# A change to a kernel

A Trainium2 kernel in raw Bass. Each change is traced through the code before it is run; then its result is given, and at the end why.

## The inputs

From the reference program:

~~~python
kernel_name = 'mk_seq_preln_d1_jaxref_r8_dc0886'
_drawn_inputs = setup_inputs
def setup_inputs(seed: int=0):
    np.random.seed(seed)
    _w = jnp.asarray
    def _L0_attn_setup():
        import jax, jax.numpy as jnp
        import numpy as np
        B, L, D = (2, 256, 128)
        H, HD = (16, 64)
        LD = 32
        key = jax.random.key(seed)
        ks = jax.random.split(key, 6)
        s = lambda fan_in: 1.0 / np.sqrt(fan_in)
        x_bld = jax.random.normal(ks[0], (B, L, D), dtype=jnp.float32)
        Wq = jax.random.normal(ks[1], (D, H, HD), dtype=jnp.float32) * s(D)
        Wkv_down = jax.random.normal(ks[2], (D, LD), dtype=jnp.float32) * s(D)
        Wk_up = jax.random.normal(ks[3], (LD, H, HD), dtype=jnp.float32) * s(LD)
        Wv_up = jax.random.normal(ks[4], (LD, H, HD), dtype=jnp.float32) * s(LD)
        Wout = jax.random.normal(ks[5], (H, HD, D), dtype=jnp.float32) * s(H * HD)
        return {'x_bld': x_bld, 'Wq': Wq, 'Wkv_down': Wkv_down, 'Wk_up': Wk_up, 'Wv_up': Wv_up, 'Wout': Wout}
    _L0_attn_in = _L0_attn_setup()
    def _L0_ffn_setup():
        import jax, jax.numpy as jnp
        import numpy as np
        TEMPERATURE = 0.5
        CAPACITY_FACTOR = 1.25
        TOP_K = 1
        key = jax.random.key(seed)
        ks = jax.random.split(key, 5)
        B, S, D, H, E = (4, 256, 128, 256, 8)
        s = 0.02
        return {'x': jax.random.normal(ks[0], (B, S, D), jnp.float32), 'gate_w': jax.random.normal(ks[1], (E, D), jnp.float32) * s, 'gate_b': jnp.zeros((E,), jnp.float32), 'rms_w': jnp.ones((E,), jnp.float32), 'w1': jax.random.normal(ks[2], (E, D, H), jnp.float32) * s, 'b1': jnp.zeros((E, H), jnp.float32), 'w2': jax.random.normal(ks[3], (E, H, D), jnp.float32) * s, 'b2': jnp.zeros((E, D), jnp.float32)}
    _L0_ffn_in = _L0_ffn_setup()
    _d = {'L0_attn_x_bld': _L0_attn_in['x_bld'], 'L0_attn_Wq': _L0_attn_in['Wq'], 'L0_attn_Wkv_down': _L0_attn_in['Wkv_down'], 'L0_attn_Wk_up': _L0_attn_in['Wk_up'], 'L0_attn_Wv_up': _L0_attn_in['Wv_up'], 'L0_attn_Wout': _L0_attn_in['Wout'], 'L0_ffn_gate_w': _L0_ffn_in['gate_w'], 'L0_ffn_gate_b': _L0_ffn_in['gate_b'], 'L0_ffn_rms_w': _L0_ffn_in['rms_w'], 'L0_ffn_w1': _L0_ffn_in['w1'], 'L0_ffn_b1': _L0_ffn_in['b1'], 'L0_ffn_w2': _L0_ffn_in['w2'], 'L0_ffn_b2': _L0_ffn_in['b2']}
    _x0 = _d['L0_attn_x_bld']
    _d['L0_attn_x_bld'] = jax.random.normal(jax.random.fold_in(jax.random.key(seed), 1), (32, 256, 128), dtype=_x0.dtype)
    del _x0
    return _d
def setup_inputs(seed=0):
    import zlib
    import numpy as np
    out = dict(_drawn_inputs(seed))
    spreads = {'L0_ffn_gate_b': (0.0, 0.1),
     'L0_ffn_rms_w': (1.0, 0.2),
     'L0_ffn_b1': (0.0, 0.1),
     'L0_ffn_b2': (0.0, 0.1)}
    factors = {}
    for name, (base, spread) in spreads.items():
        noise = np.random.default_rng([zlib.crc32(name.encode()), seed]).standard_normal(out[name].shape)
        drawn = base * np.exp(spread * noise) if base else spread * noise
        out[name] = jnp.asarray(drawn.astype(out[name].dtype))
    for name, factor in factors.items():
        out[name] = (out[name] * factor).astype(out[name].dtype)
    return out
~~~

## The kernel

This version passes the check below. Parts that the changes do not touch are left out, as marked.

~~~python
import concourse.bass as bass
from concourse import mybir
from contextlib import ExitStack
def preln_block(nc, x, Wq, Wkv, Wk_up, Wv_up, Wout, gate_w, gate_b, rms_w, w1, b1, w2, b2, out):
    F32, F32R, BF16 = mybir.dt.float32, mybir.dt.float32r, mybir.dt.bfloat16
    ALU, ACT, AX = mybir.AluOpType, mybir.ActivationFunctionType, mybir.AxisListType
    B, L, D = x.shape
    _, H, HD = Wq.shape
    C = Wkv.shape[1]
    E, _, FH = w1.shape
    P = 128
    G = P // C
    NG = H // G
    QT = L // P
    NT = B * QT
    NBUF = 3
    PR = 6
    HC = E * FH // P
# ... lines 19 to 25 left out
    KS = 3 * C
# ... lines 27 to 31 left out
    with keep:
        def sem(name):
            return keep.enter_context(nc.semaphore(name))
        def sb(name, shape, dt=F32):
            return keep.enter_context(nc.sbuf_tensor(name, shape, dt))
# ... lines 37 to 41 left out
        ident = sb("ident", [P, P])
        neg_ident = sb("neg_ident", [P, P], F32R)
        w1_raw = sb("w1_raw", [P, E, FH])
        w2_raw = sb("w2_raw", [P, HC, D])
        banks = [keep.enter_context(nc.psum_tensor(f"bank{i}", [P, 512], F32)) for i in range(2)]
        SA = keep.enter_context(nc.psum_tensor("scores_q", [P, 3, 512], F32))
        SB_ = keep.enter_context(nc.psum_tensor("scores_k", [P, 3, 512], F32))
        Qs = [sb(f"Qstack{i}", [P, H, L], F32R) for i in range(NBUF)]
        Ls = [sb(f"Lstack{i}", [P, L], F32R) for i in range(NBUF)]
        Ln = [sb(f"latent{i}", [P, QT, C], F32) for i in range(NBUF)]
        Pr = [sb(f"probs{i}", [P, PG + G * P], F32) for i in range(PR)]
        xn = sb("xn", [P, QT, D], F32)
        xnT = sb("xnT", [P, L], F32)
        xT_hi = sb("xT_hi", [P, L], F32R)
        xT_lo = sb("xT_lo", [P, L], F32R)
        q_hi = sb("q_hi", [P, NG, L], F32R)
        q_lo = sb("q_lo", [P, NG, L], F32R)
        qmax = sb("qmax", [P, H, QT], F32)
        m_hi = sb("m_hi", [H * QT, P], F32R)
        m_lo = sb("m_lo", [H * QT, P], F32R)
# ... lines 62 to 66 left out
        wk_sb = Pr[1][0:C, 0:H * HD]
        wv_sb = Pr[2][0:C, 0:H * HD]
        wo_sb = Pr[3][:, 0:H * HD].rearrange("p (g o) -> p g o", o=D)
        wqT = Pr[4][:, 0:H * HD].rearrange("p (g d) -> p g d", d=D)
# ... lines 71 to 77 stand in the diff
        mask = sb("mask", [P, L])
        one_t = sb("one_t", [P, NG, C], F32)
        neg_half = sb("neg_half", [P, SQ], F32)
        x_in = [sem(f"x_in{i}") for i in range(5)]
        wq_in, wk_in, wo_in, lat_in, ffn_in = sem("wq_in"), sem("wk_in"), sem("wo_in"), sem("lat_in"), sem("ffn_in")
        consts, zeroed = sem("consts"), sem("zeroed")
        ones_set, selects_begun = sem("ones_set"), sem("selects_begun")
        k_zeroed, wT_ready, wT_copied, v_copied = sem("k_zeroed"), sem("wT_ready"), sem("wT_copied"), sem("v_copied")
        A_ready, A_copied, vo_ready, vo_copied = sem("A_ready"), sem("A_copied"), sem("vo_ready"), sem("vo_copied")
        var_ready, rstd_done = sem("var_ready"), sem("rstd_done")
        maxima_begun = sem("maxima_begun")
        stats_done, aggr_done = sem("stats_done"), sem("aggr_done")
# ... lines 90 to 95 stand in the diff
        m_stacked = [sem(f"m_stacked{i}") for i in range(NBUF)]
        scores_ready, max_done = sem("scores_ready"), sem("max_done")
        mT_ready, mhi_done, m_done = sem("mT_ready"), sem("mhi_done"), sem("m_done")
        scoresT_ready, exp_done, masked, summed = sem("scoresT_ready"), sem("exp_done"), sem("masked"), sem("summed")
        o_ready, o_copied, d_ready, rden_done = sem("o_ready"), sem("o_copied"), sem("d_ready"), sem("rden_done")
        on_done, out_ready, x1_done, stats2_done = sem("on_done"), sem("out_ready"), sem("x1_done"), sem("stats2_done")
# ... lines 102 to 109 left out
        def columns(t, k):
            return t[:, 2 * k:2 * k + 2, :].rearrange("p a q -> p (a q)")
# ... lines 112 to 115 left out
        def later(b, k):
            return not isinstance(b, int) or b >= k
        def turn(r, u, k):
            return r + (u + k) // NBUF, (u + k) % NBUF
# ... lines 120 to 129 left out
        b1_rows = sb("b1_rows", [HC, P], F32)
        b1_col = sb("b1_col", [P, HC], F32)
        gw = sb("gw", [E, D], F32)
        gw_parts = sb("gw_parts", [P, 2, E], F32R)
        gate_rows = sb("gate_rows", [1, 2, E], F32)
        b2_rows = sb("b2_rows", [E, D], F32)
        ones = sb("ones", [E, P], F32)
        gate_bc = sb("gate_bc", [P, 2, E], F32)
        zero_col, gelu_of_zero = sb("zero_col", [P, 1]), sb("gelu_of_zero", [P, 1])
        b2_col = sb("b2_col", [D, 1], F32)
# ... lines 140 to 149 left out
        z = sb("z", [P, CT, E], F32)
        ez = sb("ez", [P, CT, E], F32)
        zmax = sb("zmax", [P, CT], F32)
# ... lines 153 to 159 stand in the diff
        b1_in, gw_in, b2_in = sem("b1_in"), sem("gw_in"), sem("b2_in")
        small_ready, gwh_done, small_done, w_hi_done, w_lo_done = [sem(n_) for n_ in
            ("small_ready", "gwh_done", "small_done", "w_hi_done", "w_lo_done")]
        st2 = sb("st2", [P, CT, 6], F32)
        st2_done, aggrs_begun = sem("st2_done"), sem("aggrs_begun")
        fv = sem("fv")
        var_done, rstd2_done, xn2_done, xT2_ready, xhi_done, xlo_done = [sem(n_) for n_ in
            ("var_done", "rstd2_done", "xn2_done", "xT2_ready", "xhi_done", "xlo_done")]
        lg_ready, ms_done, rms_done, z_done, ez_done, norm_done = [sem(n_) for n_ in
            ("lg_ready", "ms_done", "rms_done", "z_done", "ez_done", "norm_done")]
        up_ready, hhi_done, hid_done, hlo_done, down_done = [sem(n_) for n_ in
# ... lines 171 to 181 left out
        def after(c, k):
            return not isinstance(c, int) or c >= k
        with nc.Block() as block:
            @block.sync
            def _(sp):
                sp.dma_start(X[:, 0:FIRST, :], x_tiles[:, 0:FIRST, :]).then_inc(x_in[0], 16)
                sp.dma_start(wq_sb, Wq.rearrange("d h k -> d (h k)")).then_inc(wq_in, 16)
                sp.dma_start(wk_sb, Wk_up.rearrange("c h k -> c (h k)")).then_inc(wk_in, 16)
                sp.dma_start(wv_sb, Wv_up.rearrange("c h k -> c (h k)")).then_inc(wk_in, 16)
                sp.dma_start(X[:, FIRST:SQ, :], x_tiles[:, FIRST:SQ, :]).then_inc(x_in[1], 16)
                sp.dma_start(wo_sb, Wout.rearrange("(g a) k o -> (a k) g o", a=2)).then_inc(wo_in, 16)
                for n in range(1, 4):
                    sp.dma_start(X[:, SQ * n:SQ * n + SQ, :], x_tiles[:, SQ * n:SQ * n + SQ, :]).then_inc(x_in[n + 1], 16)
                sp.dma_start(w1_raw[:, :, :], w1.rearrange("e d f -> d e f")).then_inc(ffn_in, 16)
                sp.dma_start(w2_raw[:, :, :], w2.rearrange("e (a p) d -> p (e a) d", p=P)).then_inc(ffn_in, 16)
                sp.dma_start(gw[:, :], gate_w).then_inc(gw_in, 16)
                sp.dma_start(gate_rows[:, 0, :], gate_b.rearrange("(o e) -> o e", o=1)).then_inc(gw_in, 16)
                sp.dma_start(gate_rows[:, 1, :], rms_w.rearrange("(o e) -> o e", o=1)).then_inc(gw_in, 16)
# ... lines 200 to 221 stand in the diff
                    sp.wait_ge(y_done, c + 1)
                    sp.dma_start(out_tiles[:, bass.ds(c * CT, CT), :], y[u][:, :, :]).then_inc(stored[u], 16)
                chunks(sp, chunk_step)
                for u in range(2):
                    sp.wait_ge(stored[u], 16 * (NC // 2))
            @block.gpsimd
            def _(pool):
                pool.memset(ident[:, :], 0.0).then_inc(zeroed, 1)
# ... lines 230 to 249 left out
                def low_xT(b):
                    pool.wait_ge(xT_copied, b + 1)
                    pool.tensor_tensor(xT_lo[:, :], xnT[:, :], xT_hi[:, :].bitcast(F32), ALU.subtract).then_inc(xT_lo_done, 1)
# ... lines 253 to 256 left out
                def mask_probs(b, t, u):
                    pool.wait_ge(exp_done, NG * b + t + 1)
                    pool.sem_inc(selects_begun, 1)
                    blocks = Pr[(NG * u + t) % PR][:, :].rearrange("p (n q) -> p n q", q=P)
                    for part in (blocks[:, 0:2 * G:2, :], blocks[:, 2 * G:3 * G, :]):
                        ins = pool.affine_select(out=part, in_=part, compare_op=ALU.is_ge, fill=0.0, base=0,
                                                 pattern=[[0, G], [1, P]], channel_multiplier=-1)
                    ins.then_inc(masked, 1)
# ... lines 265 to 269 left out
                def divide(b):
# ... lines 271 to 274 left out
                    pool.tensor_tensor(On[:, :, :], O[:, :, :], rdb[:, :, :], ALU.mult).then_inc(on_done, 1)
# ... lines 276 to 278 left out
                def gates(c):
                    pool.wait_ge(ms_done, c + 1)
                    pool.tensor_tensor(rms[:, :], ms[:, :], neg_half[:, 0:CT], ALU.pow).then_inc(rms_done, 1)
                    pool.wait_ge(z_done, c + 1)
                    pool.tensor_tensor(ez[:, :, :].rearrange("p j e -> p (j e)"), euler[:, :],
                                       z[:, :, :].rearrange("p j e -> p (j e)"), ALU.pow).then_inc(ez_done, 1)
# ... lines 285 to 297 stand in the diff
                    mask_probs(i, 3, u)
                    if isinstance(i, int) and i in (1, 2):
                        root(SQ * (i + 1), SQ, 4 * i + 3)
                batches(pool, step)
                divide(B - 1)
# ... lines 303 to 309 left out
            def _(act):
# ... lines 311 to 315 left out
                for s in range(2):
                    half = slice(HD * s, HD * s + HD)
                    act.activation(wkT[half, :, s, :], SB_[half, 2, 0:H // 2 * C].rearrange("p (g c) -> p g c", c=C),
                                   ACT.Copy).then_inc(wT_copied, 1)
                act.activation(wvT, SB_[:, 2, H // 2 * C:H * C].rearrange("p (g c) -> p g c", c=C), ACT.Copy).then_inc(v_copied, 1)
                def copy_A():
                    act.wait_ge(A_ready, 1)
                    act.activation(A_hi[:, :, :].rearrange("p h c -> p (h c)"), SA[:, 0, :], ACT.Copy, scale=float(HD) ** -0.5)
                    act.activation(A_full, SA[:, 0, :], ACT.Copy, scale=float(HD) ** -0.5).then_inc(A_copied, 1)
                def copy_vo():
                    act.wait_ge(vo_ready, 1)
                    for s in range(2):
                        ins = act.activation(Wvo[:, s::2, :], SB_[:, s, 0:NG // 2 * D].rearrange("p (t o) -> p t o", o=D), ACT.Copy)
# ... lines 329 to 354 stand in the diff
                        act.wait_ge(on_done, b)
                    act.activation(O[:, t, :], banks[int(t != 1)][:, 0:L], ACT.Copy).then_inc(o_copied, 1)
                def exps(b, t, u):
                    act.wait_ge(scoresT_ready, NG * b + t + 1)
                    if t >= 2 and later(b, 1):
                        act.wait_ge(d_ready, b)
                    if t < 2 and later(b, 2):
                        act.wait_ge(d_ready, b - 1)
                    bank = score_banks(b, t)
# ... lines 364 to 405 stand in the diff
                        if more and k == 10:
                            high_x(c + 1, 1 - u)
                        act.wait_ge(up_ready, HC * c + k + 1)
                        if k >= NH or after(c, 1):
                            act.wait_ge(down_done, HC * c + k + 1 - NH)
                        act.activation(h_hi[k % NH][:, :], up_banks[k % RU], ACT.Gelu,
                                       bias=b1_col[:, k:k + 1]).then_inc(hhi_done, 1)
                        act.activation(hid[k % NH][:, :], up_banks[k % RU], ACT.Gelu,
                                       bias=b1_col[:, k:k + 1]).then_inc(hid_done, 1)
                chunks(act, chunk_step)
            @block.vector
            def _(dve):
                dve.memset(wkT, 0.0).then_inc(k_zeroed, 1)
# ... lines 419 to 424 stand in the diff
                        ins = dve.bn_stats(stats[:, k, :], X[:, k, :])
                    ins.then_inc(stats_done, 1)
# ... lines 427 to 431 left out
                    dve.tensor_scalar(std[:, first:first + n], mv[:, first:first + n, 1], EPS, None,
                                      ALU.add).then_inc(var_ready, 1)
                def normalize(b):
                    if later(b, 1):
                        dve.wait_ge(xT_ready, b)
                    for s in range(QT):
                        n = bass.ds(b * QT + s, 1)
                        ins = dve.tensor_scalar(xn[:, s, :], X[:, n, :].rearrange("p o d -> p (o d)"),
# ... lines 440 to 454 stand in the diff
                            if a_ == 0:
                                part, late = bank[:, 0, j * P:j * P + P], mask[:, P:L]
                            else:
                                part, late = bank[:, a_, j % 2 * L:j % 2 * L + L], mask[:, :]
                            ins = dve.tensor_tensor_reduce(part, part, late, 1.0, MASKED, ALU.add, ALU.max,
                                                           qmax[:, G * t + j, min(a_, 1):min(a_, 1) + 1])
                        ins.then_inc(max_done, 1)
                def split_max(b, r, u):
                    dve.wait_ge(mT_ready, b + 1)
                    if later(b, 1):
                        rr, uu = turn(r, u, -1)
                        dve.wait_ge(m_stacked[uu], 32 * (rr + 1))
# ... lines 467 to 544 left out
                def finish(c, r, u):
# ... lines 546 to 549 left out
                    for k in range(CT):
                        n = bass.ds(c * CT + k, 1)
                        ins = dve.scalar_tensor_tensor(y[u][:, k, :], bank_y[:, k * D:k * D + D], norm[u][:, k:k + 1],
                                                       X[:, n, :].rearrange("p o d -> p (o d)"), ALU.mult, ALU.add)
                    ins.then_inc(y_done, 1)
                def low_weights(k):
                    dve.wait_ge(w_hi_done, k + 1)
                    raw, high, low = ((w1_raw, w1_hi, w1_lo), (w2_raw, w2_hi, w2_lo))[k]
# ... lines 558 to 588 stand in the diff
                normalize(2)
                dve.wait_ge(consts, 3)
                for t in range(NG):
                    maxima(0, t)
# ... lines 593 to 597 left out
                def step(i, r, u, ahead):
# ... lines 599 to 607 left out
                    if not ahead:
                        low_x(0, 0)
                        dve.wait_ge(small_done, 1)
# ... lines 611 to 621 stand in the diff
                        normalize_chunk(0, 0)
                    if ahead:
                        maxima(i + 1, 3)
                        split_max(i + 1, *turn(r, u, 1))
# ... lines 626 to 666 left out
            def _(pe):
# ... lines 668 to 683 left out
                def weights_vo():
                    pe.wait_ge(wo_in, 16)
                    pe.wait_ge(v_copied, 1)
                    for h in range(H):
                        g, s, t, j = h // 2, h % 2, h % G, h // G
                        rows = slice(HD * s, HD * s + HD)
                        ins = pe.matmul(SB_[C * j:C * j + C, s, t // 2 * D:t // 2 * D + D], wvT[rows, g, :], wo_sb[rows, g, :],
                                        start=True, stop=True)
                    ins.then_inc(vo_ready, 1)
# ... lines 693 to 721 stand in the diff
                    before = 2 if isinstance(b, int) and b == 0 else 1
                    for a_ in some:
                        if t >= before or later(b, 1):
                            pe.wait_ge(max_done, 3 * (NG * b + t - before) + a_ + 1)
                        if t == 0 and a_ == 0 and later(b, 1):
                            pe.wait_ge(m_done, b)
                        for j in range(G) if a_ == 0 else range(2 * a_ - 2, 2 * a_):
                            h = G * t + j
                            if a_ == 0:
                                ins = pe.matmul(bank[:, 0, j * P:j * P + P], Qs[u][0:KS, h, 0:P], Ls[u][0:KS, 0:P],
                                                start=True, stop=True)
                            else:
                                ins = pe.matmul(bank[:, a_, j % 2 * L:j % 2 * L + L], Qs[u][0:KS, h, P:L], Ls[u][0:KS, :],
                                                start=True, stop=True)
                        ins.then_inc(scores_ready, 1)
                def scores_T(b, t, u):
                    K = KS + 2
                    bank = score_banks(b, t)
                    for a_ in range(2):
                        h = G * t + 2 * a_
                        pe.matmul(bank[:, a_, :], Ls[u][0:K, 0:P], Qs[u][0:K, h:h + 2, :].rearrange("p h q -> p (h q)"),
                                  start=True, stop=True)
                    pe.matmul(bank[:, 2, :], Ls[u][0:K, P:L], Qs[u][0:K, G * t:G * t + G, P:L],
                              start=True, stop=True).then_inc(scoresT_ready, 1)
# ... lines 746 to 751 left out
                def weigh(b, t, u, bank):
                    pe.wait_ge(masked, NG * b + t + 1)
                    for s, j, p, q in parts(u, t):
                        ins = pe.matmul(bank[C * j:C * j + C, q], Ln[u][:, s, :], p, start=(s == 0), stop=(s == 1),
                                        skip_group_check=True)
                    ins.then_inc(o_ready, 1)
                def sums(b, u, bank):
                    for t in range(NG):
# ... lines 760 to 766 left out
                        else:
                            pe.wait_ge(masked, NG * b + t + 1)
                            for s, j, p, q in parts(u, t):
                                ins = pe.matmul(bank[C * j:C * j + C, q], one_t[:, t, :], p, start=False, stop=(s == 1),
                                                skip_group_check=True)
# ... lines 772 to 791 left out
                def logits(c, u):
                    pe.wait_ge(xlo_done, c + 1)
                    for k in range(CT):
# ... lines 795 to 798 left out
                        ins = pe.matmul(bank_x(c)[:, at:at + E], x_lo[u][:, tok], gw_parts[:, 0, :], start=False, stop=True,
                                        skip_group_check=True)
# ... lines 801 to 815 left out
                def turn_y(c):
# ... lines 817 to 819 left out
                    for j in range(CT):
                        ins = pe.transpose(bank_y[:, j * D:j * D + D], yT[:, j * P:j * P + P], ident[:, :])
                    ins.then_inc(yT_turned, 1)
                def turn_small():
# ... lines 824 to 837 stand in the diff
                pe.wait_ge(lat_lo_done, 1)
                queries(0, 1)
                pe.wait_ge(neg_ready, 1)
                queries_rest(0, 0)
                queries_rest(0, 1)
# ... lines 843 to 850 stand in the diff
                queries_rest(1, 0)
                queries_rest(1, 1)
# ... lines 853 to 935 stand in the diff
                batches(pe, step)
                pe.wait_ge(exp_done, NG * B)
                def chunk_step(c, r, u, more):
                    if not after(c, 1):
# ... lines 940 to 984 left out
~~~

## The check

Each version is built for the chip and then run in the instruction-level simulator with its race detector on. The run must end, and the outputs must be finite and agree with the reference within bounds. A version can fail by a data race, a semaphore race, a deadlock, NaN or inf, wrong values, a read of memory that it has not written, or a refusal by the build. The simulator fills memory that was never written with NaN and refuses most reads of bytes that still belong to an earlier tile. The race detector takes semaphore waits and drains, with what follows from them, as order. Queue order serves between TensorE's matmuls and transposes, except in the row-tile case below; on another engine it does not order a compute instruction's write after an earlier compute instruction's read, whatever the distance. It also counts as data races, when nothing orders them, two engines on one PSUM bank and 32-partition quadrant, reads included; two matmuls from different row tiles of one tiling mode into one bank and quadrant; and two Pool instructions in which different Q7 cores both read or both write the same 16 partitions, the cores being counted from each operand's start partition. A wait on an engine's compute instruction covers its earlier compute instructions. Most reads of SBUF or PSUM bytes last written under another tensor's name are refused, padding included.

## Change 1, to the kernel above

~~~diff
--- before.py
+++ after.py
@@ -71,7 +71,8 @@
         wkT = Pr[5][:, 0:H * C].rearrange("p (g s c) -> p g s c", s=2, c=C)
         wvT = Pr[5][:, H * C:H * C + H // 2 * C].rearrange("p (g c) -> p g c", c=C)
         wlat = sb("wlat", [P, C], F32)
-        wlat_hi, wlat_lo = sb("wlat_hi", [P, 3, C], F32R), sb("wlat_lo", [P, 3, C], F32R)
+        wlat_hi, wlat_lo = sb("wlat_hi", [P, KS], F32R), sb("wlat_lo", [P, KS], F32R)
+        less_high, both = sb("less_high", [P, KS], F32R), sb("both", [P, C], F32R)
         A_hi, A_lo = sb("A_hi", [P, H, C], F32R), sb("A_lo", [P, H, C], F32R)
         A_full = O[:, 0:H * C // L, :].rearrange("p t q -> p (t q)")
         Wvo = sb("Wvo", [P, NG, D], F32)
@@ -90,6 +91,7 @@
         xn_ready, xT_ready, xT_copied, xT_lo_done = sem("xn_ready"), sem("xT_ready"), sem("xT_copied"), sem("xT_lo_done")
         wlat_hi_done, wlat_done, A_lo_done = sem("wlat_hi_done"), sem("wlat_done"), sem("A_lo_done")
         lat_ready, lat_hi_done, lat_lo_done = sem("lat_ready"), sem("lat_hi_done"), sem("lat_lo_done")
+        lat_rest, select_zeroed, select_ready = sem("lat_rest"), sem("select_zeroed"), sem("select_ready")
         q_ready, q_hi_done, q_rest, q_lo_done = sem("q_ready"), sem("q_hi_done"), sem("q_rest"), sem("q_lo_done")
         neg_ready, rdb_in = sem("neg_ready"), sem("rdb_in")
         q_stacked = [[sem(f"q_stacked{i}_{t}") for t in range(NG)] for i in range(NBUF)]
@@ -153,7 +155,7 @@
         g = sb("g", [P, CT], F32)
         norm = [sb(f"norm{u}", [P, CT], F32) for u in range(2)]
         def bank_x(c):
-            return SB_[:, 0, :] if after(c, 1) else banks[0][:, :]
+            return SB_[:, 0, :] if after(c, 1) else banks[1][:, :]
         bank_y = SB_[:, 1, :]
         up_banks = [SB_[:, 2, :], SA[:, 0, :], SA[:, 1, :], SA[:, 2, :]]
         sum_banks = [banks[1], banks[0]]
@@ -200,22 +202,34 @@
                 sp.dma_start(b2_rows[:, :], b2).then_inc(b2_in, 16)
                 sp.dma_start(b1_rows[:, :], b1.rearrange("e (a p) -> (e a) p", p=P)).then_inc(b1_in, 16)
                 def stack_q(b, r, u):
-                    for k, src, done in ((0, q_hi, q_hi_done), (2, q_hi, q_hi_done), (1, q_lo, q_lo_done)):
-                        sp.wait_ge(done, 2 * b + 2)
-                        for t in range(NG):
-                            sp.dma_start(Qs[u][k * C:(k + 1) * C, G * t:G * t + G, :].bitcast(F32),
-                                         src[t * C:(t + 1) * C, :, :].bitcast(F32)).then_inc(q_stacked[u][t], 16)
+                    sp.wait_ge(q_hi_done, 2 * b + 2)
+                    for t in range(NG):
+                        sp.dma_start(Qs[u][0:2 * C, G * t:G * t + G, :].rearrange("p h q -> p (h q)").bitcast(F32),
+                                     q_hi[t * C:(t + 1) * C, :, :].rearrange("c j q -> c (j q)").bitcast(F32).unsqueeze(1).to_broadcast(
+                                         [C, 2, G * L])).then_inc(q_stacked[u][t], 16)
+                    sp.wait_ge(q_lo_done, 2 * b + 2)
+                    for t in range(NG):
+                        sp.dma_start(Qs[u][2 * C:KS, G * t:G * t + G, :].bitcast(F32),
+                                     q_lo[t * C:(t + 1) * C, :, :].bitcast(F32)).then_inc(q_stacked[u][t], 16)
+                def stack_m(b, r, u):
+                    sp.wait_ge(m_done, b + 1)
+                    for k, src in enumerate((m_hi, m_lo)):
+                        sp.dma_start(Qs[u][KS + k:KS + k + 1, :, :].rearrange("o h (s q) -> o (h s) q", q=P).bitcast(F32),
+                                     src[:, :].bitcast(F32)).then_inc(m_stacked[u], 16)
                 def spread_sums(b):
                     sp.wait_ge(rden_done, b + 1)
                     for t in range(NG):
                         sp.dma_start(rdb[:, t, :], rden[t::NG, :].unsqueeze(1).to_broadcast([P // NG, NG, L])).then_inc(rdb_in, 16)
                 stack_q(0, 0, 0)
                 stack_q(1, 0, 1)
+                stack_m(0, 0, 0)
                 def step(i, r, u, ahead):
                     if later(i, 1):
                         spread_sums(i - 1)
                     if ahead >= 2:
                         stack_q(i + 2, *turn(r, u, 2))
+                    if ahead:
+                        stack_m(i + 1, *turn(r, u, 1))
                 batches(sp, step)
                 spread_sums(B - 1)
                 def chunk_step(c, r, u, more):
@@ -285,13 +299,13 @@
                 def step(i, r, u, ahead):
                     if ahead == 1:
                         rsqrt_var(0, 0)
+                    if ahead >= 2:
+                        low_xT(i + 2)
                     mask_probs(i, 0, u)
-                    if ahead >= 2:
-                        low_xT(i + 2)
                     sum_probs(i, 0, u)
-                    mask_probs(i, 1, u)
                     if later(i, 1):
                         divide(i - 1)
+                    mask_probs(i, 1, u)
                     mask_probs(i, 2, u)
                     sum_probs(i, 1, u)
                     sum_probs(i, 2, u)
@@ -329,26 +343,29 @@
                     ins.then_inc(vo_copied, 1)
                 def copy_xT(b):
                     act.wait_ge(xT_ready, b + 1)
-                    act.activation(xT_hi[:, :], banks[0][:, 0:L], ACT.Copy)
-                    act.activation(xnT[:, :], banks[0][:, 0:L], ACT.Copy).then_inc(xT_copied, 1)
+                    act.activation(xT_hi[:, :], banks[1][:, 0:L], ACT.Copy)
+                    act.activation(xnT[:, :], banks[1][:, 0:L], ACT.Copy).then_inc(xT_copied, 1)
+                def copy_tokens(u):
+                    return act.activation(Ln[u][:, :, :].rearrange("p s c -> p (s c)"), banks[1][:, L:L + QT * C], ACT.Copy)
                 def high_latents(b, u):
                     act.wait_ge(lat_ready, b + 1)
-                    act.activation(Ls[u][0:KS, :], banks[0][0:KS, 0:L], ACT.Copy)
-                    act.activation(Ln[u][:, :, :].rearrange("p s c -> p (s c)"), banks[0][:, L:L + QT * C],
-                                   ACT.Copy).then_inc(lat_hi_done, 1)
-                def high_queries(b, before):
+                    ins = act.activation(Ls[u][0:KS, :], banks[1][0:KS, 0:L], ACT.Copy)
+                    if later(b, 1):
+                        ins = copy_tokens((u + NBUF - 1) % NBUF)
+                    ins.then_inc(lat_hi_done, 1)
+                def low_latents(b, u):
+                    act.wait_ge(lat_rest, b + 1)
+                    act.activation(Ls[u][0:2 * C, :], banks[1][0:2 * C, 0:L], ACT.Copy).then_inc(lat_lo_done, 1)
+                def stacks_gone(before):
                     if before is not None:
                         for t in range(NG):
-                            act.wait_ge(q_stacked[before[1]][t], 16 * 3 * (before[0] + 1))
-                    for dst, ready, done in ((q_hi, q_ready, q_hi_done), (q_lo, q_rest, q_lo_done)):
-                        for k in range(2):
-                            act.wait_ge(ready, 2 * b + k + 1)
-                            act.activation(columns(dst, k), banks[1 - k][:, :], ACT.Copy).then_inc(done, 1)
-                def stack_m(b, r, u):
-                    act.wait_ge(m_done, b + 1)
-                    for k, src in enumerate((m_hi, m_lo)):
-                        act.dma_start(Qs[u][KS + k:KS + k + 1, :, :].rearrange("o h (s q) -> o (h s) q", q=P).bitcast(F32),
-                                     src[:, :].bitcast(F32)).then_inc(m_stacked[u], 16)
+                            act.wait_ge(q_stacked[before[1]][t], 16 * 2 * (before[0] + 1))
+                def high_half(b, k):
+                    act.wait_ge(q_ready, 2 * b + k + 1)
+                    act.activation(columns(q_hi, k), banks[k][:, :], ACT.Copy).then_inc(q_hi_done, 1)
+                def low_half(b, k):
+                    act.wait_ge(q_rest, 2 * b + k + 1)
+                    act.activation(columns(q_lo, k), banks[k][:, :], ACT.Copy).then_inc(q_lo_done, 1)
                 def copy_o(b, t):
                     act.wait_ge(o_ready, NG * b + t + 1)
                     if later(b, 1):
@@ -364,42 +381,54 @@
                     act.activation(Pr[(NG * u + t) % PR][:, 0:PG], bank[:, :, :].rearrange("p a q -> p (a q)"), ACT.Exp).then_inc(exp_done, 1)
                 copy_xT(0)
                 high_latents(0, 0)
+                low_latents(0, 0)
                 copy_A()
-                high_queries(0, None)
+                high_half(0, 0)
+                high_half(0, 1)
+                low_half(0, 0)
+                low_half(0, 1)
                 copy_vo()
                 copy_xT(1)
                 high_latents(1, 1)
-                high_queries(1, (0, 0))
+                low_latents(1, 1)
+                stacks_gone((0, 0))
+                high_half(1, 0)
+                high_half(1, 1)
+                low_half(1, 0)
+                low_half(1, 1)
                 def high_x(c, u):
                     act.wait_ge(xT2_ready, c + 1)
                     act.activation(x_hi[u], bank_x(c), ACT.Copy).then_inc(xhi_done, 1)
-                stack_m(0, 0, 0)
                 def step(i, r, u, ahead):
+                    if ahead >= 2:
+                        copy_xT(i + 2)
                     exps(i, 0, u)
                     if ahead >= 2:
-                        copy_xT(i + 2)
-                    if ahead == 1:
+                        high_latents(i + 2, (u + 2) % NBUF)
+                        low_latents(i + 2, (u + 2) % NBUF)
+                        stacks_gone(turn(r, u, 1))
+                        high_half(i + 2, 0)
+                    elif ahead:
+                        act.wait_ge(lat_ready, B + 1)
+                        copy_tokens((u + 1) % NBUF).then_inc(lat_hi_done, 1)
                         act.wait_ge(ffn_in, 32)
                         act.activation(w1_hi, w1_raw[:, :, :], ACT.Copy).then_inc(w_hi_done, 1)
-                    if not ahead:
+                    else:
                         high_x(0, 0)
                     exps(i, 1, u)
-                    if ahead == 1:
+                    if ahead >= 2:
+                        high_half(i + 2, 1)
+                        low_half(i + 2, 0)
+                        low_half(i + 2, 1)
+                    elif ahead:
                         act.activation(w2_hi, w2_raw[:, :, :], ACT.Copy).then_inc(w_hi_done, 1)
                         act.wait_ge(small_done, 1)
-                    if ahead >= 2:
-                        high_latents(i + 2, (u + 2) % NBUF)
-                        high_queries(i + 2, turn(r, u, 1))
                     exps(i, 2, u)
-                    copy_o(i, 0)
-                    copy_o(i, 1)
                     exps(i, 3, u)
                     if not ahead:
                         act.activation(gelu_of_zero[:, :], zero_col[:, :], ACT.Gelu)
-                    if ahead:
-                        stack_m(i + 1, *turn(r, u, 1))
-                    copy_o(i, 2)
-                    copy_o(i, 3)
+                    for t in range(NG):
+                        copy_o(i, t)
                 batches(act, step)
                 def chunk_step(c, r, u, more):
                     for k in range(HC):
@@ -419,6 +448,7 @@
                 for u in range(NBUF):
                     ins = dve.memset(Ls[u][KS:P, :].bitcast(F32), -1.0)
                 ins.then_inc(ones_set, 1)
+                dve.memset(less_high[:, :].bitcast(F32), 0.0).then_inc(select_zeroed, 1)
                 def token_stats(piece, load, first, n):
                     dve.wait_ge(x_in[load], 16)
                     for k in range(first, first + n):
@@ -440,15 +470,11 @@
                                                 mv[:, n, 0:1].rearrange("p o d -> p (o d)"), rstd[:, n],
                                                 ALU.subtract, ALU.mult)
                     ins.then_inc(xn_ready, 1)
-                def low_latents(b, u):
-                    dve.wait_ge(lat_hi_done, b + 1)
-                    dve.tensor_tensor(Ls[u][2 * C:KS, :], banks[0][2 * C:KS, 0:L], Ls[u][2 * C:KS, :].bitcast(F32),
-                                      ALU.subtract).then_inc(lat_lo_done, 1)
-                def maxima(b, t, some=(0, 1, 2)):
+                def maxima(b, t):
                     bank = query_banks(b, t)
                     if t == 0 and later(b, 1):
                         dve.wait_ge(mT_ready, b)
-                    for a_ in some:
+                    for a_ in range(3):
                         dve.wait_ge(scores_ready, 3 * (NG * b + t) + a_ + 1)
                         dve.sem_inc(maxima_begun, 1)
                         for j in range(G) if a_ == 0 else range(2 * a_ - 2, 2 * a_):
@@ -558,31 +584,38 @@
                     dve.tensor_tensor(low, raw[:, :, :], high.bitcast(F32), ALU.subtract).then_inc(w_lo_done, 1)
                 def small_weights():
                     dve.wait_ge(small_ready, 1)
-                    dve.tensor_copy(gw_parts[:, 0, :], banks[0][:, HC:HC + E]).then_inc(gwh_done, 1)
+                    dve.wait_ge(lat_hi_done, B + 1)
+                    dve.tensor_copy(gw_parts[:, 0, :], banks[1][:, HC:HC + E]).then_inc(gwh_done, 1)
                     dve.wait_ge(gwh_done, 1)
-                    dve.tensor_tensor(gw_parts[:, 1, :], banks[0][:, HC:HC + E], gw_parts[:, 0, :].bitcast(F32), ALU.subtract)
-                    dve.tensor_copy(gate_bc[:, 0, :], banks[0][:, HC + E:HC + 2 * E])
-                    dve.tensor_scalar(gate_bc[:, 1, :], banks[0][:, HC + 2 * E:HC + 3 * E], 2.0, None, ALU.mult)
-                    dve.tensor_copy(b1_col[:, :], banks[0][:, 0:HC])
-                    dve.tensor_copy(b2_col[:, :], banks[0][:, D:D + 1]).then_inc(small_done, 1)
+                    dve.tensor_tensor(gw_parts[:, 1, :], banks[1][:, HC:HC + E], gw_parts[:, 0, :].bitcast(F32), ALU.subtract)
+                    dve.tensor_copy(gate_bc[:, 0, :], banks[1][:, HC + E:HC + 2 * E])
+                    dve.tensor_scalar(gate_bc[:, 1, :], banks[1][:, HC + 2 * E:HC + 3 * E], 2.0, None, ALU.mult)
+                    dve.tensor_copy(b1_col[:, :], banks[1][:, 0:HC])
+                    dve.tensor_copy(b2_col[:, :], banks[1][:, D:D + 1]).then_inc(small_done, 1)
                 dve.wait_ge(lat_in, 16)
-                thrice = wlat[:, :].unsqueeze(1).to_broadcast([P, 3, C])
-                dve.tensor_copy(wlat_hi[:, :, :], thrice).then_inc(wlat_hi_done, 1)
-                dve.wait_ge(wlat_hi_done, 1)
-                dve.tensor_tensor(wlat_lo[:, :, :], thrice, wlat_hi[:, :, :].bitcast(F32), ALU.subtract).then_inc(wlat_done, 1)
+                def twice(w):
+                    return w[:, 0:2 * C].rearrange("p (c r) -> p c r", r=2)
+                wlat2 = wlat[:, :].unsqueeze(2).to_broadcast([P, C, 2])
+                dve.tensor_copy(twice(wlat_hi), wlat2).then_inc(wlat_hi_done, 1)
+                dve.tensor_copy(wlat_hi[:, 2 * C:KS], wlat[:, :]).then_inc(wlat_hi_done, 1)
+                dve.wait_ge(wlat_hi_done, 2)
+                dve.tensor_tensor(twice(wlat_lo), wlat2, twice(wlat_hi).bitcast(F32), ALU.subtract).then_inc(wlat_done, 1)
+                dve.tensor_tensor(wlat_lo[:, 2 * C:KS], wlat[:, :], wlat_hi[:, 2 * C:KS].bitcast(F32),
+                                  ALU.subtract).then_inc(wlat_done, 1)
                 token_stats(0, 0, 0, FIRST)
                 dve.wait_ge(consts, 1)
                 dve.tensor_scalar(neg_ident[:, :], ident[:, :], -1.0, None, ALU.mult).then_inc(neg_ready, 1)
+                dve.wait_ge(select_zeroed, 1)
+                dve.tensor_scalar(twice(less_high)[:, :, 1], ident[:, 0:2 * C:2], -1.0, None, ALU.mult).then_inc(select_ready, 1)
+                dve.tensor_tensor(both[:, :], ident[:, 0:2 * C:2], ident[:, 1:2 * C:2], ALU.add).then_inc(select_ready, 1)
                 dve.wait_ge(rstd_done, 1)
                 normalize(0)
                 normalize(1)
-                low_latents(0, 0)
                 token_stats(1, 1, FIRST, SQ - FIRST)
                 dve.wait_ge(A_copied, 1)
                 dve.tensor_tensor(A_lo[:, :, :].rearrange("p h c -> p (h c)"), A_full,
                                   A_hi[:, :, :].rearrange("p h c -> p (h c)").bitcast(F32), ALU.subtract).then_inc(A_lo_done, 1)
                 token_stats(2, 2, SQ, SQ // 2)
-                low_latents(1, 1)
                 token_stats(3, 2, SQ + SQ // 2, SQ // 2)
                 token_stats(4, 3, 2 * SQ, SQ // 2)
                 dve.wait_ge(rstd_done, 2)
@@ -611,11 +644,7 @@
                         gate_in(0)
                         low_weights(0)
                     if ahead:
-                        maxima(i + 1, 2, (0,))
-                    if ahead >= 2:
-                        low_latents(i + 2, (u + 2) % NBUF)
-                    if ahead:
-                        maxima(i + 1, 2, (1, 2))
+                        maxima(i + 1, 2)
                     if ahead == 2:
                         chunk_stats(0, 0)
                     if ahead == 1:
@@ -693,29 +722,33 @@
                 def transpose_x(b):
                     pe.wait_ge(xn_ready, b + 1)
                     for s in range(QT):
-                        ins = pe.transpose(banks[0][:, s * P:s * P + P], xn[:, s, :], ident[:, :])
+                        ins = pe.transpose(banks[1][:, s * P:s * P + P], xn[:, s, :], ident[:, :])
                     ins.then_inc(xT_ready, 1)
-                def latents_by_token(b):
-                    pe.wait_ge(xT_copied, b + 1)
+                def latents_by_token(u):
                     for s in range(QT):
-                        pe.matmul(banks[0][:, L + s * C:L + s * C + C], xnT[:, s * P:s * P + P], wlat[:, :],
-                                  start=True, stop=True)
+                        ins = pe.matmul(banks[1][:, L + s * C:L + s * C + C], Ls[u][0:2 * C, s * P:s * P + P], both[0:2 * C, :],
+                                        start=True, stop=True)
+                    return ins
                 def latents(b):
                     pe.wait_ge(xT_lo_done, b + 1)
                     for m, (w, xs) in enumerate(((wlat_hi, xT_hi), (wlat_lo, xT_hi), (wlat_hi, xT_lo))):
-                        ins = pe.matmul(banks[0][0:KS, 0:L], w[:, :, :].rearrange("p k c -> p (k c)"), xs[:, :],
-                                        start=(m == 0), stop=(m == 2))
+                        ins = pe.matmul(banks[1][0:KS, 0:L], w[:, :], xs[:, :], start=(m == 0), stop=(m == 2),
+                                        skip_group_check=True)
                     ins.then_inc(lat_ready, 1)
+                def latents_rest(b, u):
+                    pe.wait_ge(lat_hi_done, b + 1)
+                    pe.matmul(banks[1][0:KS, 0:L], less_high[0:KS, :], Ls[u][0:KS, :], start=False, stop=True,
+                              skip_group_check=True).then_inc(lat_rest, 1)
                 def queries(b, k):
                     for t in range(2 * k, 2 * k + 2):
                         for m, (w, xs) in enumerate(((A_hi, xT_hi), (A_lo, xT_hi), (A_hi, xT_lo))):
-                            ins = pe.matmul(banks[1 - k][:, t % 2 * L:t % 2 * L + L],
+                            ins = pe.matmul(banks[k][:, t % 2 * L:t % 2 * L + L],
                                             w[:, G * t:G * t + G, :].rearrange("p h c -> p (h c)"), xs[:, :],
                                             start=(m == 0 and t % 2 == 0), stop=(m == 2), skip_group_check=True)
                     ins.then_inc(q_ready, 1)
                 def queries_rest(b, k):
                     pe.wait_ge(q_hi_done, 2 * b + k + 1)
-                    pe.matmul(banks[1 - k][:, :], neg_ident[:, :], columns(q_hi, k), start=False, stop=True,
+                    pe.matmul(banks[k][:, :], neg_ident[:, :], columns(q_hi, k), start=False, stop=True,
                               skip_group_check=True).then_inc(q_rest, 1)
                 def scores(b, t, u, some=(0, 1, 2)):
                     bank = query_banks(b, t)
@@ -824,14 +857,15 @@
                     pe.wait_ge(gw_in, 48)
                     pe.wait_ge(b2_in, 16)
                     pe.wait_ge(b1_in, 16)
-                    pe.transpose(banks[0][:, 0:HC], b1_rows[:, :], ident[0:HC, 0:HC])
-                    pe.transpose(banks[0][:, HC:HC + E], gw[:, :], ident[0:E, 0:E])
-                    pe.matmul(banks[0][:, HC + E:HC + 3 * E], ones[0:1, :], gate_rows[:, :, :].rearrange("o a e -> o (a e)"), start=True, stop=True)
-                    pe.matmul(banks[0][:, D:D + 1], b2_rows[:, :], ones[:, 0:1], start=True, stop=True).then_inc(small_ready, 1)
+                    pe.transpose(banks[1][:, 0:HC], b1_rows[:, :], ident[0:HC, 0:HC])
+                    pe.transpose(banks[1][:, HC:HC + E], gw[:, :], ident[0:E, 0:E])
+                    pe.matmul(banks[1][:, HC + E:HC + 3 * E], ones[0:1, :], gate_rows[:, :, :].rearrange("o a e -> o (a e)"), start=True, stop=True)
+                    pe.matmul(banks[1][:, D:D + 1], b2_rows[:, :], ones[:, 0:1], start=True, stop=True).then_inc(small_ready, 1)
                 transpose_x(0)
-                pe.wait_ge(wlat_done, 1)
-                latents_by_token(0)
+                pe.wait_ge(wlat_done, 2)
                 latents(0)
+                pe.wait_ge(select_ready, 2)
+                latents_rest(0, 0)
                 weights_A()
                 pe.wait_ge(A_lo_done, 1)
                 queries(0, 0)
@@ -843,8 +877,10 @@
                 weights_vo()
                 pe.wait_ge(q_lo_done, 2)
                 transpose_x(1)
-                latents_by_token(1)
+                pe.wait_ge(xT_copied, 2)
+                latents_by_token(0)
                 latents(1)
+                latents_rest(1, 1)
                 queries(1, 0)
                 pe.wait_ge(lat_lo_done, 2)
                 queries(1, 1)
@@ -853,83 +889,94 @@
                 pe.wait_ge(ones_set, 1)
                 pe.wait_ge(vo_copied, 1)
                 for t in range(NG):
-                    pe.wait_ge(q_stacked[0][t], 16 * 3)
+                    pe.wait_ge(q_stacked[0][t], 16 * 2)
                     scores(0, t, 0)
                 transpose_max(0)
                 pe.wait_ge(q_lo_done, 4)
-                pe.wait_ge(q_stacked[1][0], 16 * 3)
+                pe.wait_ge(q_stacked[1][0], 16 * 2)
                 scores(1, 0, 1)
-                def scores_of(b, t, r, u, some=(0, 1, 2)):
-                    pe.wait_ge(q_stacked[u][t], 16 * 3 * (r + 1))
-                    scores(b, t, u, some)
                 def step(i, r, u, ahead):
                     r1, u1 = turn(r, u, 1)
-                    pe.wait_ge(m_stacked[u], 32 * (r + 1))
+                    r2, u2 = turn(r, u, 2)
+                    if ahead:
+                        pe.wait_ge(q_stacked[u1][1], 16 * 2 * (r1 + 1))
+                        scores(i + 1, 1, u1, (0, 1))
                     if later(i, 1):
-                        pe.wait_ge(exp_done, NG * i - (0 if ahead else 1))
-                    scores_T(i, 0, u)
-                    if ahead:
-                        scores_of(i + 1, 1, r1, u1)
-                    if later(i, 1):
-                        pe.wait_ge(rden_done, i)
+                        pe.wait_ge(o_copied, NG * i)
                     if ahead >= 2:
                         transpose_x(i + 2)
                     elif ahead:
                         turn_small()
+                        latents_by_token(u1).then_inc(lat_ready, 1)
                     else:
                         transpose_chunk(0)
+                    pe.wait_ge(m_stacked[u], 32 * (r + 1))
+                    if later(i, 1):
+                        pe.wait_ge(exp_done, NG * i)
+                    scores_T(i, 0, u)
+                    if ahead:
+                        scores(i + 1, 1, u1, (2,))
+                    if ahead >= 2:
+                        pe.wait_ge(xT_copied, i + 3)
+                        latents_by_token(u1)
+                        if later(i, 1):
+                            pe.wait_ge(rden_done, i)
+                        pe.wait_ge(xT_lo_done, i + 3)
+                        queries(i + 2, 0)
+                        latents(i + 2)
                     pe.wait_ge(exp_done, NG * i + (1 if ahead else 0))
                     scores_T(i, 1, u)
-                    if ahead >= 2:
-                        latents_by_token(i + 2)
-                        scores_of(i + 1, 2, r1, u1, (0,))
-                        latents(i + 2)
+                    if ahead:
+                        pe.wait_ge(q_stacked[u1][2], 16 * 2 * (r1 + 1))
+                        scores(i + 1, 2, u1, (0,))
+                    if ahead >= 2:
+                        latents_rest(i + 2, u2)
+                    if ahead:
                         scores(i + 1, 2, u1, (1,))
-                        if later(i, 1):
-                            pe.wait_ge(o_copied, NG * i)
-                        queries(i + 2, 0)
-                        scores(i + 1, 2, u1, (2,))
+                    if ahead >= 2:
                         pe.wait_ge(lat_lo_done, i + 3)
                         queries(i + 2, 1)
-                        scores_of(i + 1, 3, r1, u1, (0,))
+                    if ahead:
+                        scores(i + 1, 2, u1, (2,))
+                    if ahead >= 2:
                         queries_rest(i + 2, 0)
-                        queries_rest(i + 2, 1)
-                    elif ahead:
-                        scores_of(i + 1, 2, r1, u1)
-                        scores_of(i + 1, 3, r1, u1, (0,))
-                    else:
+                    if ahead:
+                        pe.wait_ge(q_stacked[u1][3], 16 * 2 * (r1 + 1))
+                        scores(i + 1, 3, u1, (0,))
+                    if not ahead:
                         pe.wait_ge(small_done, 1)
                         logits(0, 0)
                     pe.wait_ge(exp_done, NG * i + (2 if ahead else 1))
                     scores_T(i, 2, u)
+                    if ahead >= 2:
+                        queries_rest(i + 2, 1)
                     if ahead:
                         scores(i + 1, 3, u1, (1, 2))
-                    if ahead >= 2:
-                        pe.wait_ge(q_lo_done, 2 * i + 5)
-                    else:
-                        pe.wait_ge(o_copied, NG * i)
-                    weigh(i, 0, u, banks[1])
-                    if ahead >= 2:
-                        pe.wait_ge(q_lo_done, 2 * i + 6)
-                    elif ahead:
-                        pe.wait_ge(small_done, 1)
-                    else:
-                        pe.wait_ge(ms_done, 1)
-                    weigh(i, 1, u, banks[0])
                     pe.wait_ge(exp_done, NG * i + (3 if ahead else 2))
                     scores_T(i, 3, u)
-                    pe.wait_ge(o_copied, NG * i + 2)
+                    if ahead >= 2:
+                        pe.wait_ge(q_lo_done, 2 * i + 6)
                     if later(i, 1):
                         project(i - 1, banks[0], (0,))
                     if ahead:
                         transpose_max(i + 1)
                     if later(i, 1):
                         project(i - 1, banks[0], (1,))
-                    if ahead >= 2:
-                        scores_of(i + 2, 0, *turn(r, u, 2))
-                    weigh(i, 2, u, banks[1])
+                    if ahead == 1:
+                        pe.wait_ge(small_done, 1)
+                        pe.wait_ge(lat_hi_done, B + 1)
+                    elif not ahead:
+                        pe.wait_ge(ms_done, 1)
+                    weigh(i, 0, u, banks[1])
                     if later(i, 1):
                         pe.wait_ge(x1_done, i)
+                    weigh(i, 1, u, banks[0])
+                    pe.wait_ge(o_copied, NG * i + 1)
+                    weigh(i, 2, u, banks[1])
+                    if ahead >= 2:
+                        pe.wait_ge(q_stacked[u2][0], 16 * 2 * (r2 + 1))
+                        scores(i + 2, 0, u2)
+                    pe.wait_ge(o_copied, NG * i + 2)
                     sums(i, u, banks[0])
                     pe.wait_ge(o_copied, NG * i + 3)
                     weigh(i, 3, u, banks[1])
~~~

### Trace

1. Hunks in order.
 - Tensors: `wlat_hi`/`wlat_lo` become [P, 96]; new `less_high`, `both`.
 - New semaphores `lat_rest`, `select_zeroed`, `select_ready`. `bank_x(0)` moves to banks[1].
 - SP: `stack_q` uses two DMAs per t; `stack_m` comes from ACT.
 - Pool: `low_xT` and `divide` move earlier.
 - ACT: x, latent and token copies read banks[1]; `low_latents` arrives; query halves use banks[k]; step reordered.
 - DVE: `low_latents` goes; selectors are built; `small_weights` reads banks[1].
 - PE: `latents_by_token` reads `Ls`; `latents_rest` is new; step reordered.

2. Values. C=32, KS=96, B=32. Do the latent rows still match the query rows? `twice(w)` puts weight c in columns 2c and 2c+1, with 64:96 a third copy. `latents` thus leaves the whole latent c in rows 2c, 2c+1 and 64+c. The first copy rounds all 96 into `Ls`. `twice(less_high)[:, :, 1]` gives less_high[2c, 2c+1] = -1, all else 0, so `latents_rest` subtracts the rounded row 2c from PSUM row 2c+1 only. The second copy of rows 0:64 leaves hi at 2c and lo at 2c+1. `Qs` rows 0:64 come from `[C, 2, G * L]`, so rows 2c and 2c+1 both hold q_hi[c]; rows 64:96 hold q_lo against hi. The three products are intact. The destination [64, 1024] against source [32, 2, 1024] has the form of `rdb[:, t, :]` against [32, 4, 256].

3. First writers. `less_high` is memset whole, then `dve.wait_ge(select_zeroed, 1)` precedes the strided write. `both` is written whole; both[2c, c] = both[2c+1, c] = 1, so `Ls` times `both` is hi+lo per token. PE waits `select_ready` 2. Both wlat splits increment twice and are awaited at 2. Operands are F32R on both sides.

4. Written bits in banks[1]. Does a start clear the latent partial before `latents_rest`? The Trainium skill's PSUM page says a starting matmul clears the bank's bits in its quadrants, not the data. Token matmuls come before `latents`; between `latents` and `latents_rest` only score banks are written. The bits of columns 0:256 stay set, so the subtraction accumulates. Token data at 256:320 survives.

5. Bank order at the start. `transpose_x(0)`, `latents(0)`, `latents_rest` use banks[1]; `queries(0, 1)` waits `lat_lo_done` 1. `transpose_x(1)` waits `q_lo_done` 2. Tokens of batch 0 wait `xT_copied` 2. ACT copies them in `high_latents(1, 1)` into Ln[(1+2)%3] = Ln[0]. `queries(1, 1)` waits `lat_lo_done` 2. Step 0's `transpose_x(2)` follows `q_lo_done` 4.

6. Middle trip, i=4, u=1. PE waits `o_copied` 16 before `transpose_x(6)` in banks[1], so `weigh(3, 3)` has been evacuated. Tokens read Ls[2], batch 5, and go to Ln[(0+2)%3] = Ln[2]. Ln[2]'s former readers, `weigh(2, ...)`, are behind ACT's earlier `o_ready` waits. banks[0] takes `queries(6, 0)` after `rden_done` 4. `project(3)` waits `q_lo_done` 14, which equals 2·6+2. `weigh(4, 0)` is past that too; `weigh(4, 1)` waits `x1_done` 4; `weigh(4, 2)` waits `o_copied` 17; `sums` waits 18.

7. Can ACT and PE block each other in that trip? ACT: `copy_xT`, exp 0, high then low latents, half 0, exp 1, half 1, low halves, exps 2 and 3, copies. PE issues transposes, scores_T 0, tokens, query 0, latents; then after exp 0, scores_T 1, `latents_rest`, query 1, `queries_rest` 0; after exp 1, scores_T 2 and `queries_rest` 1. `latents_rest` needs `high_latents`, which precedes exp 1. `queries_rest(6, 1)` needs `high_half(6, 1)`, which follows exp 1 and is not behind exp 2. No cycle.

8. Buffers reused under DMA. `stacks_gone` waits 32·(r+1) on the preceding slot: two DMAs of 16 each, agreeing with PE's `16 * 2`. Qs[u2] was last read by batch i-1's scores_T, ahead of `queries(i+2)` on PE and so of `q_hi_done`. `stack_m(i+1)` waits `m_done` after `transpose_max(i+1)`, past scores_T of i-2. SP's queue order, spread(i-1), stack_q(i+2), stack_m(i+1), asks for events in the order PE produces them.

9. xT buffers. `copy_xT(6)` overwrites xnT, which Pool reads in `low_xT(5)`. PE waited `xT_lo_done` 6 in the previous trip, before `transpose_x(6)`, so `xT_ready` carries that order. xT_lo is rewritten after `xT_copied`, hence after all PE reads.

10. Pool. `low_xT` now precedes `mask_probs(i, 0)`; its `xT_copied` comes from ACT's first action of the step, which needs no mask of batch i. `divide(i-1)` needs `rdb_in`, from `rden_done`, with no link to masks 1 to 3.

11. PE issues `scores(i+1, 1)` parts 0 and 1 ahead of scores_T. Its waits are `max_done` of (i+1, 0), `q_stacked`, and `lat_lo_done` met a step before. The bank choices are left out, but the per-part `max_done` wait still guards the query bank, and `exp_done` NG·i guards the score bank.

12. Another move: `x1_done` i is now awaited before `scores(i+2, 0)`, which formerly preceded it. If DVE took `maxima(i+2, 0)` before the residual of i-1, this would be a cycle. DVE's tail after `split_max` is left out; `project` and `transpose_max` are both issued beforehand, so nothing printed closes a cycle.

13. Last trips. At i=30, `turn_small` and token matmuls raise `lat_ready` to 33; ACT waits `B + 1` = 33, copies Ln for batch 31, and raises `lat_hi_done` to 33. DVE waits 33 before reading banks[1], so ACT and DVE never read it together. PE waits `small_done` and 33 before `weigh(30, 0)`. The removed `rden_done` wait matters for `project(29, banks[0])`: its input On follows divide, `rdb_in` and `rden_done`. `project`'s own wait is left out. At i=31, banks[1] holds chunk 0 after `o_copied` 124, and `ms_done` precedes `weigh(31, 0)`.

14. Growth is about 512 bytes per partition; the total cannot be formed.

15. No printed fault remains. The riskiest new access is the in-place subtraction in banks[1], closed by `pe.wait_ge(lat_hi_done, b + 1)` and the intact bits. The residual doubt is the unseen DVE order in step 12. Forecast: the check is passed.

Verdict before the run: it passes the check (chance of passing: 75 in 100).

### Result

The version passed the check.

## Why change 1 passed

A near version failed with a data race:

~~~text
PsumBankConflict: PSUM bank conflict (core 0): PE WRITE(bank1) and the earlier Activation READ(bank1) both use PSUM bank 1, partitions 0-31, and nothing orders them: the earlier instruction is Activation instruction #21 and engine PE is only synchronized with Activation instructions through #20.
Prior Instruction I-816 : ACT Activation out=[dt.float32@latent0_set:[[64, 128], [1, 64]]] in=[dt.float32@bank1_set+256:[[512, 128], [1, 64]], 0, 1, 0] func=ActivationFunctionType.Copy 
[cut]
~~~

From that version to this one:

~~~diff
--- before.py
+++ after.py
@@ -350,7 +350,8 @@
                 def high_latents(b, u):
                     act.wait_ge(lat_ready, b + 1)
-                    act.activation(Ls[u][0:KS, :], banks[1][0:KS, 0:L], ACT.Copy).then_inc(lat_hi_done, 1)
+                    ins = act.activation(Ls[u][0:KS, :], banks[1][0:KS, 0:L], ACT.Copy)
                     if later(b, 1):
-                        copy_tokens((u + NBUF - 1) % NBUF)
+                        ins = copy_tokens((u + NBUF - 1) % NBUF)
+                    ins.then_inc(lat_hi_done, 1)
                 def low_latents(b, u):
                     act.wait_ge(lat_rest, b + 1)
@@ -584,4 +585,5 @@
                 def small_weights():
                     dve.wait_ge(small_ready, 1)
+                    dve.wait_ge(lat_hi_done, B + 1)
                     dve.tensor_copy(gw_parts[:, 0, :], banks[1][:, HC:HC + E]).then_inc(gwh_done, 1)
                     dve.wait_ge(gwh_done, 1)
~~~

The easiest place to break is banks[1], where the latent product and the previous batch's tokens sit together. After `lat_ready`, ACT makes two reads: the `Ls[u][0:KS, :]` copy and, for later batches, `copy_tokens`. PE then writes the same bank in `latents_rest`, whose only guard is `pe.wait_ge(lat_hi_done, b + 1)`. That wait protects the second read only if the increment rides on it. This version does so: `ins` is reassigned to the `copy_tokens` result and `ins.then_inc(lat_hi_done, 1)` comes last.

The near version incremented on the first copy. Its message shows ACT #21, a Copy from `bank1_set+256` to `latent0_set`, with PE synchronized only through #20. That fits `copy_tokens(0)` inside `high_latents(1, 1)`; the PE write is likely `latents_rest(1, 1)`, since the message does not name it. Columns 256 onward and columns 0:256 differ, but the checker and the Trainium skill's PSUM page count conflicts by bank and 32-partition quadrant.

The line added in the second hunk, `dve.wait_ge(lat_hi_done, B + 1)`, keeps DVE's reads of banks[1] behind PE's token matmuls and ACT's token copy in the `ahead == 1` step. Increments total 32 plus 1, equal to B + 1. A run with only that line missing: not run.

On a chip. No chip run of this version is shown, and a pass in the simulator leaves that open.

The trace in hindsight. The outcome was right and the reasons nearly complete. Step 15 named the in-place subtraction in banks[1] and `pe.wait_ge(lat_hi_done, b + 1)`, but no step checked that the increment stands on the token copy rather than on the `Ls` copy, which is what decides the case. Step 13 closed the matching ACT and DVE pair at the last trips with the right count, 33. Steps 11, 12 and 13 leaned on left-out bank choices, the DVE tail and the wait inside `project`; the pass settles, for the simulator, the cycle feared in step 12 and the doubts over `project` and the bank choices.

To carry over. When a copy is added beside another of the same engine that reads the same PSUM bank and quadrants, check that the semaphore releasing the bank's next writer is incremented by the last of the reads, or by a later compute instruction or drain of that engine, even where the columns are disjoint.
